# A change to a kernel

A Trainium2 kernel in raw Bass. Each change is traced through the code before it is run; then its result is given, and at the end why.

## The inputs

From the reference program:

~~~python
kernel_name = 'mk_seq_preln_d1_jaxref_r8_be47e3'
~~~

The reference program's inputs, by name, type and shape:

~~~text
L0_attn_x: float32 [2, 1024, 128]
L0_attn_Wq: float32 [128, 128]
L0_attn_bq: float32 [128]
L0_attn_Wk: float32 [128, 128]
L0_attn_bk: float32 [128]
L0_attn_Wv: float32 [128, 128]
L0_attn_bv: float32 [128]
L0_attn_Wo: float32 [128, 128]
L0_attn_bo: float32 [128]
L0_ffn_Wq: float32 [128, 128]
L0_ffn_bq: float32 [128]
L0_ffn_Wk: float32 [128, 128]
L0_ffn_bk: float32 [128]
L0_ffn_Wv: float32 [128, 128]
L0_ffn_bv: float32 [128]
L0_ffn_Wp: float32 [128, 128]
L0_ffn_bp: float32 [128]
L0_ffn_Wr: float32 [15, 128]
L0_ffn_br: float32 [15]
L0_ffn_Ws: float32 [2, 128]
L0_ffn_bs: float32 [2]
L0_ffn_temperature: float32 [16, 1, 1]
L0_ffn_query_embedding: float32 [16, 1, 8]
~~~

## The kernel

This version passes the check below. Parts that the changes do not touch are left out, as marked.

~~~python
import concourse.bass as bass
from concourse import mybir
from contextlib import ExitStack
F32 = mybir.dt.float32
BF16 = mybir.dt.bfloat16
ALU = mybir.AluOpType
ACT = mybir.ActivationFunctionType
AX = mybir.AxisListType
B, S, D, H = 2, 1024, 128, 16
DH = D // H
TILES = S // 128
HALF = 512
PAIRS = H // 2
SEGMENTS = 2 * B
ALL_PAIRS = SEGMENTS * PAIRS
NG = H - 1
TOP = 3
EPS = 1e-5
COMBOS = 6
CROWS = COMBOS * DH
MROWS = 3 * DH
MAIN_PARTS = {"q": (0, 0, 1), "k": (1, 0, 0)}
VROW = DH + 1
VPAIR = 2 * TILES * VROW
AHEAD = 4
FIRST_STEPS = (2, 1, 2, 1, 2, 1, 2, 1)
W_COLS = {}
_at = 0
for _name, _n in (("q1", D), ("k1", D), ("v1", D), ("o1", D), ("q2", D), ("k2", D), ("v2", D),
                  ("p2", D + NG + 2), ("ident", D), ("same_head", D)):
    W_COLS[_name] = (_at, _at + _n)
    _at += _n
W_WIDTH = _at
COLS = ["bq1", "bk1", "bq2", "bk2", "qe", "temp"]
R_COLS = {}
# ... lines 36 to 38 left out
    _at += _n
R_WIDTH = _at
OUTW = D + NG + 2
EXTRA = {}
def _plan():
    def put(at, kind, g, n):
        EXTRA[at] = (kind, g, n)
    for at, kind, n in (((1, 0), "t", 0), ((1, 1), "t", 1), ((1, 2), "q", 0), ((1, 3), "q", 1),
                        ((1, 6), "k", 0), ((1, 7), "k", 1), ((2, 0), "v", 0), ((2, 1), "v", 1)):
        put(at, kind, 1, n)
    for b in range(B):
        p = PAIRS * (b + 1) + 1
        for s, kind, n in ((1, "y", 0), (2, "y", 1), (8, "t", 0), (9, "t", 1), (10, "q", 0), (11, "q", 1),
                           (14, "n", 0), (15, "n", 1), (16, "k", 0), (17, "k", 1), (18, "v", 0), (19, "v", 1)):
            put((p + s // TILES, s % TILES), kind, b if kind == "y" else B + b, n)
    for n in range(3):
        put((ALL_PAIRS - 1, n + 1), "z", 0, n)
_plan()
SUMS_STEP, SUMS_AT = 6, [PAIRS, 2 * PAIRS, ALL_PAIRS - 2]
TURN_STEP = 5
def later(p, s, steps):
    return (p + (s + steps) // TILES, (s + steps) % TILES)
def extra_at(p, s):
    return [EXTRA[p, s]] if isinstance(p, int) and (p, s) in EXTRA else []
def extras_before(p, s=0):
    return sum(at < (p, s) for at in EXTRA)
# ... lines 65 to 67 left out
def moe_attention_program(nc, x, wmat, wcol, wrow, out, qc, kc, os_, rs_):
    ctx = ExitStack()
    with ctx:
        def sb(name, shape, dt=F32):
            return ctx.enter_context(nc.sbuf_tensor(name, shape, dt))
        def sem(name):
            return ctx.enter_context(nc.semaphore(name))
        X = sb("X", [128, B, TILES, D])
        W = sb("W", [128, W_WIDTH])
        C = sb("C", [128, len(COLS)])
        R = sb("R", [128, R_WIDTH])
# ... lines 79 to 84 left out
        stats = sb("stats", [128, TILES, 6])
        mv = sb("mv", [128, TILES, 2])
        var = sb("var", [128, TILES])
        half_neg = sb("half_neg", [128, TILES])
        rstd = sb("rstd", [128, TILES])
        neg_mean = sb("neg_mean", [128, TILES])
        shift = sb("shift", [128, TILES])
        XN = sb("XN", [128, TILES, D])
        XNT = sb("XNT", [128, S])
        QT = sb("QT", [128, S])
        QR = sb("QR", [128, S])
        KR = sb("KR", [128, S])
        QB = sb("QB", [128, 3, S], BF16)
        KB = sb("KB", [128, 3, S], BF16)
        SQ = sb("SQ", [128, S])
        N2 = sb("N2", [128, S])
        LN2 = sb("LN2", [128, S])
        Y = sb("Y", [128, S])
        VA = sb("VA", [128, ALL_PAIRS, VPAIR])
        STQ = sb("STQ", [128, 2, 2, S], BF16)
        STK = sb("STK", [128, 2, S], BF16)
        MXQ = sb("MXQ", [128, 2, 2, S], BF16)
        MXK = sb("MXK", [128, 2, S], BF16)
        VR = sb("VR", [128, 2, VPAIR])
        NM = sb("NM", [128, 2, 2 * TILES])
        NB = sb("NB", [2 * TILES, 2, 2, 128], BF16)
        PT = sb("PT", [128, 2, 4, HALF])
        E = sb("E", [128, 2, HALF])
        ON = sb("ON", [128, S])
        DEN = sb("DEN", [128, S])
        DC = sb("DC", [128, 128])
        RC = sb("RC", [128, 128])
        RDEN = sb("RDEN", [128, S])
        ONN = sb("ONN", [128, S])
        Z = sb("Z", [128, TILES, OUTW])
        GL = sb("GL", [128, TILES, NG + 2])
        GE = sb("GE", [128, TILES, NG + 2])
        GM = sb("GM", [128, 2, TILES])
        T8 = sb("T8", [128, TILES, 8])
        GS = sb("GS", [128, 2, TILES])
        GR = sb("GR", [128, 2, TILES])
        G3 = sb("G3", [128, 3, TILES])
        SW = sb("SW", [128, TILES, 2])
        gate = sb("gate", [128, TILES])
        ST = ctx.enter_context(nc.psum_tensor("ST", [128, 2, HALF], F32))
        MX = ctx.enter_context(nc.psum_tensor("MX", [128, 2, 2 * HALF], F32))
        PV = ctx.enter_context(nc.psum_tensor("PV", [128, HALF], F32))
        XB = ctx.enter_context(nc.psum_tensor("XB", [128, HALF], F32))
        last_bank = [ST[:, 0, :], ST[:, 1, :], XB[:, :]]
        first_bank = {("t", 0): ST[:, 0, :], ("t", 1): ST[:, 1, :], ("q", 0): MX[:, 0, 0:HALF],
                      ("q", 1): MX[:, 0, HALF:], ("k", 0): MX[:, 1, 0:HALF], ("k", 1): MX[:, 1, HALF:],
                      ("v", 0): XB[:, :], ("v", 1): PV[:, :]}
        FIRST = [("t", 0), ("t", 1), ("q", 0), ("k", 0), ("q", 1), ("k", 1), ("v", 0), ("v", 1)]
# ... lines 138 to 145 left out
        small_ready = sem("small_ready")
# ... lines 147 to 149 left out
        st_ready, exp_done = sem("st_ready"), sem("exp_done")
        mx_ready, mx_taken = sem("mx_ready"), sem("mx_taken")
        nm_first, nm_ready = sem("nm_first"), sem("nm_ready")
        pv_done, evac = sem("pv_done"), sem("evac")
        e_store = [sem(f"e_store{u}") for u in range(2)]
        first_full = sem("first_full")
        xb_full = sem("xb_full")
        stats_dve, var_ready, ln_pool = sem("stats_dve"), sem("var_ready"), sem("ln_pool")
        xn_first, xn_ready = sem("xn_first"), sem("xn_ready")
        xnt_ready = sem("xnt_ready")
        q_first, q_rest, q_second = sem("q_first"), sem("q_rest"), sem("q_second")
        k_first, k_rest, k_second = sem("k_first"), sem("k_rest"), sem("k_second")
        v_ready, sq_act, n_act = sem("v_ready"), sem("sq_act"), sem("n_act")
        q_third, k_third, q_pool = sem("q_third"), sem("k_third"), sem("q_pool")
        first_main, first_rest = sem("first_main"), sem("first_rest")
        main_stored, rest_stored = sem("main_stored"), sem("rest_stored")
        on_loaded, dc_loaded, dc_ready, rc_stored, r_loaded = (sem("on_loaded"), sem("dc_loaded"),
                                                               sem("dc_ready"), sem("rc_stored"), sem("r_loaded"))
        on_ready, last_dve = sem("on_ready"), sem("last_dve")
        biased, y_taken = sem("biased"), sem("y_taken")
        z_ready, z_taken = sem("z_ready"), sem("z_taken")
        g_dve, g_act, out_ready, out_stored = sem("g_dve"), sem("g_act"), sem("out_ready"), sem("out_stored")
        ITERATIONS = ALL_PAIRS // 2
        SPANS = [(0, 1), (1, 2), (2, 4), (4, 5), (5, 6), (6, 8), (8, 9), (9, 10), (10, 15), (15, 16)]
        def xb_use(p, s):
            return p + 1 + extras_before(p, s) + (s >= TURN_STEP)
        G_STEPS, G_BEFORE = 18, 5
        block = ctx.enter_context(nc.Block())
        def wait(eng, s, value):
            if not isinstance(value, int) or value > 0:
                eng.wait_ge(s, value)
        def store_main(eng, g, q=True):
            for c, part in enumerate(MAIN_PARTS["q" if q else "k"]):
                eng.dma_start((qc if q else kc)[c, D * g:D * (g + 1), :], QB[:, part, :] if q else KB[:, 2 - part, :])\
                   .then_inc(main_stored if g else first_main, 16)
        def store_rest(eng, g, q=True):
            scratch, B3 = (qc, QB) if q else (kc, KB)
            eng.dma_start(scratch[3:6, D * g:D * (g + 1), :].rearrange("c p t -> p c t"), B3[:, :, :])\
               .then_inc(rest_stored if g else first_rest, 16)
        MAIN, REST = 6 * 16, 2 * 16
        @block.sync
        def _(sp):
# ... lines 192 to 216 left out
            def store_result(p, u):
                for hh in range(2):
                    for qh in range(2):
                        g = 2 * hh + qh
                        sp.dma_start(os_[bass.ds(2 * p + hh, 1), qh], E[32 * g:32 * g + VROW, u, :])\
                          .then_inc(e_store[u], 16)
            def pair(p, u, first=False, left=3):
                if left >= 1:
                    if not first:
                        sp.wait_ge(pv_done, TILES * p)
                    load_scores(p + 1, 1 - u)
                if not first:
                    sp.wait_ge(evac, p)
                    store_result(p - 1, 1 - u)
                if left >= 3:
                    sp.wait_ge(mx_ready, 2 * TILES * (p + 2))
                    load_max(p + 3, 1 - u)
                if left >= 1:
                    sp.wait_ge(nm_ready, p + 2)
                    load_shift(1 - u)
# ... lines 237 to 274 left out
                with sp.Fori(4 * g + 2, 4 * g + 6) as k:
                    pair(2 * k + 1, 1)
                    pair(2 * k + 2, 0)
            for left in (2, 1, 0):
                p = ALL_PAIRS - 1 - left
                pair(p, p % 2, left=left)
            sp.wait_ge(evac, ALL_PAIRS)
            store_result(ALL_PAIRS - 1, 1)
            for b in range(B):
                sp.wait_ge(out_ready, b + 1)
                sp.dma_start(out[b * S:(b + 1) * S].rearrange("(t p) c -> p t c", p=128), X[:, b])\
                  .then_inc(out_stored, 16)
            sp.wait_ge(out_stored, 16 * B)
            sp.wait_ge(rc_stored, 16 * 3)
            for u in range(2):
                sp.wait_ge(e_store[u], ALL_PAIRS // 2 * 64)
        @block.tensor
        def _(pe):
            def maxima(pm, u, qt, it):
                if qt == 0 and isinstance(pm, int) and pm == 0:
                    pe.wait_ge(ld_first, 12 * 16)
                elif qt == 0:
                    pe.wait_ge(ld_mx[u], 64 * (it + u))
                for hh in range(2):
                    wait(pe, mx_taken, 2 * TILES * pm + 2 * qt + hh - 1)
                    for kh in range(2):
                        here = slice(kh * HALF, (kh + 1) * HALF)
                        last = nc.tensor.matmul(MX[:, hh, here], MXQ[:, u, hh, qt * 128:(qt + 1) * 128],
                                                MXK[:, u, here], start=True, stop=True)
                    last.then_inc(mx_ready, 1)
            bank_use = [None]
            def wait_bank(turned):
                if bank_use[0] is None:
                    wait(pe, nm_ready, turned)
                    return
                kind, g, n = bank_use[0]
                if kind == "q" and g >= B:
                    pe.wait_ge(sq_act, 2 * (g - B) + n + 1)
                elif kind == "n":
                    pe.wait_ge(n_act, 4 * (g - B) + n + 1)
                else:
                    reader = {"t": xnt_ready, "q": q_rest, "k": k_rest, "v": v_ready, "y": y_taken, "z": z_taken}
                    pe.wait_ge(reader[kind], 2 * g + n + 1)
                bank_use[0] = None
            def turn_maxima(pm, u):
                pe.wait_ge(mx_taken, 2 * TILES * pm + 2 * TILES)
                wait_bank(pm)
                nc.tensor.transpose(XB[0:2 * TILES, 0:128], NM[:, u, :], w["ident"]).then_inc(xb_full, 1)
# ... lines 323 to 330 left out
            def values(p, u, s):
                pe.wait_ge(exp_done, 4 * TILES * p + 4 * s + 4)
                if s == 0:
                    wait(pe, evac, p)
                for j in range(4):
                    half, hh = j // 2, j % 2
                    g = 2 * hh + half
                    v = (hh * TILES + s) * VROW
                    last = nc.tensor.matmul(PV[32 * g:32 * g + VROW, :], VR[:, u, v:v + VROW],
                                            PT[:, s % 2, j, :], start=(s == 0), stop=(s == TILES - 1))
                last.then_inc(pv_done, 1)
            def pair(p, u, it, first=False, left=2):
                pe.wait_ge(ld_st[u], 80 * it + 80)
                pe.wait_ge(ld_m[u], 64 * it + 64)
                for s in range(TILES):
                    if s == TURN_STEP and left >= 1:
                        turn_maxima(p + 1, 1 - u)
                    scores(p, u, s, 0)
                    for i, (ahead, qt) in enumerate(due(s, first)):
                        if i == 1:
                            scores(p, u, s, 1)
                        if ahead <= left:
                            maxima(p + ahead, (u + ahead) % 2, qt, it + (u + ahead) // 2)
                    if len(due(s, first)) == 1:
                        scores(p, u, s, 1)
                    if s > 0:
                        values(p, u, s - 1)
                    elif not first:
                        values(p - 1, 1 - u, TILES - 1)
                    for kind, g, n in extra_at(p, s):
                        wait_bank(min(p + 1 + (s >= TURN_STEP), ALL_PAIRS))
                        tile(kind, g, n, XB[:, :]).then_inc(xb_full, 1)
                        bank_use[0] = (kind, g, n)
            def body(it, first=False, last=False):
                pair(2 * it, 0, it, first, left=1 if last else 2)
                pair(2 * it + 1, 1, it, left=0 if last else 2)
            def tile(kind, g, n, to):
# ... lines 368 to 375 left out
                        last = nc.tensor.transpose(to[:, t * 128:(t + 1) * 128], XN[:, 4 * n + t, :], w["ident"])
# ... lines 377 to 383 left out
                        last = nc.tensor.matmul(to[:, t * 128:(t + 1) * 128], XNT[:, k * 128:(k + 1) * 128],
                                                w[f"v{layer}"], start=True, stop=True)
                elif kind == "n":
                    pe.wait_ge(sq_act, 2 * (g - B) + n + 1)
                    last = nc.tensor.matmul(to, w["same_head"], SQ[:, here], start=True, stop=True)
                elif kind == "y":
                    pe.wait_ge(on_ready, g + 1)
                    for t in range(4):
                        k = 4 * n + t
                        last = nc.tensor.matmul(to[:, t * 128:(t + 1) * 128], ONN[:, k * 128:(k + 1) * 128],
                                                w["o1"], start=True, stop=True)
                else:
                    pe.wait_ge(on_ready, B + g + 1)
                    for t in range(3 * n, min(3 * n + 3, TILES)):
                        last = nc.tensor.matmul(to[:, t % 3 * OUTW:(t % 3 + 1) * OUTW],
                                                ONN[:, t * 128:(t + 1) * 128], w["p2"], start=True, stop=True)
                return last
            pe.wait_ge(w_loaded, 48)
            pe.wait_ge(scaled, 2)
            for kind, n in FIRST:
                tile(kind, 0, n, first_bank[kind, n]).then_inc(first_full, 1)
# ... lines 405 to 412 left out
                    wait_bank(2 * lo + 1)
                    with pe.Fori(lo, hi) as it:
                        body(it)
            values(ALL_PAIRS - 1, 1, TILES - 1)
            pe.wait_ge(exp_done, 4 * TILES * ALL_PAIRS)
            for n in range(3):
                tile("z", 1, n, last_bank[n]).then_inc(z_ready, 1)
        @block.scalar
        def _(act):
            def pair(p, u, it, first=False):
                for s in range(TILES):
                    step = TILES * p + s
                    for j in range(4):
                        n = 4 * step + j
                        act.wait_ge(st_ready, n + 1)
                        if j == 0:
                            wait(act, pv_done, step - 1)
                        nc.scalar.activation(PT[:, s % 2, j, :], ST[:, j % 2, :], ACT.Exp).then_inc(exp_done, 1)
                        if s == 1 and j == 1 and not first:
                            copy_out(p, 1 - u, 64 * (it - 1 + u))
                    for name, g, n in act_extras.pop((p, s), []) if isinstance(p, int) else []:
                        act_extra(name, g, n, p, s)
# ... lines 435 to 438 left out
            def body(it, first=False):
                pair(2 * it, 0, it, first)
                pair(2 * it + 1, 1, it)
            def act_extra(name, g, n, p, s, full=None):
# ... lines 443 to 469 left out
                elif name == "q second":
                    act.wait_ge(q_rest, 2 * g + n + 1)
                    nc.scalar.copy(QB[:, 1, here], QR[:, here]).then_inc(q_second, 1)
                elif name == "k second":
                    act.wait_ge(k_rest, 2 * g + n + 1)
                    nc.scalar.copy(KB[:, 1, here], KR[:, here]).then_inc(k_second, 1)
                elif name == "n":
                    nc.scalar.copy(N2[:, here], src).then_inc(n_act, 1)
                elif name == "rsqrt":
                    r = g - B
                    act.wait_ge(n_act, 4 * r + 2)
                    nc.scalar.activation(LN2[:, :], N2[:, :], ACT.Ln).then_inc(n_act, 1)
                    act.wait_ge(n_act, 4 * r + 3)
                    nc.scalar.activation(Y[:, :], LN2[:, :], ACT.Exp, scale=-0.5).then_inc(n_act, 1)
                elif name == "gates":
                    gates(g)
            def gates(b):
                act.wait_ge(g_dve, G_STEPS * b + G_BEFORE)
                nc.scalar.activation(GE[:, :, :], GL[:, :, :], ACT.Exp).then_inc(g_act, 1)
            act.wait_ge(x_loaded[0], 16)
            act.wait_ge(ln_pool, 2)
# ... lines 491 to 506 left out
            for (p, s), (kind, g, n) in sorted(EXTRA.items()):
                after = later(p, s, 1)
                if kind in ("t", "q", "k", "n"):
                    act_extras.setdefault((p, s), []).append((kind, g, n))
                if kind == "k" or (kind == "q" and g < B):
                    act_extras.setdefault(after, []).append((kind + " second", g, n))
                if kind == "n" and n == 1:
                    act_extras.setdefault(after, []).append(("rsqrt", g, n))
                if kind == "z" and n == 2:
                    act_extras.setdefault(after, []).append(("gates", g, n))
            for lo, hi in SPANS:
# ... lines 518 to 526 left out
        def _(dve):
            def maximum(pm, u, qt):
                for hh in range(2):
                    dve.wait_ge(mx_ready, 2 * TILES * pm + 2 * qt + hh + 1)
                    c = hh * TILES + qt
                    nc.vector.tensor_reduce(NM[:, u, c:c + 1], MX[:, hh, :], AX.X, ALU.max, negate=True)\
                      .then_inc(mx_taken, 1)
            def split_maxima(pm, u, stored, use):
                dve.wait_ge(xb_full, use + 1)
                wait(dve, ld_m[u], stored)
                nc.vector.tensor_copy(NB[:, u, 0, :], XB[0:2 * TILES, 0:128]).then_inc(nm_first, 1)
                dve.wait_ge(nm_first, pm + 1)
                nc.vector.tensor_tensor(NB[:, u, 1, :], XB[0:2 * TILES, 0:128], NB[:, u, 0, :], ALU.subtract)\
                  .then_inc(nm_ready, 1)
            def pair(p, u, it, extras, left=2, first=False):
                for s in range(TILES):
                    if s == TURN_STEP and left >= 1:
                        split_maxima(p + 1, 1 - u, 64 * (it + u), p + 1 + extras)
                    for ahead, qt in due(s, first):
                        if ahead <= left:
                            maximum(p + ahead, (u + ahead) % 2, qt)
                    for kind, g, n in norm_steps.get((p, s), []) if isinstance(p, int) else []:
                        if kind == "stats":
                            token_stats(g, g - B, n)
                        else:
                            norm(g)
                    if s == SUMS_STEP and isinstance(p, int) and p in SUMS_AT:
                        reciprocals(SUMS_AT.index(p))
                    for kind, g, n in extra_at(p, s):
                        use = xb_use(p, s)
                        extras += 1
                        if kind in ("q", "k", "v", "y", "z"):
                            dve_extra(kind, g, n, XB[:, :], use)
                        if kind == "z" and n == 2:
                            gates(0)
            def body(it, extras, first=False, last=False):
                pair(2 * it, 0, it, extras, left=1 if last else 2, first=first)
                if isinstance(it, int):
                    extras = extras_before(2 * it + 1)
                pair(2 * it + 1, 1, it, extras, left=0 if last else 2)
            def dve_extra(kind, g, n, src, use=None, full=None):
                layer = 1 if g < B else 2
                here = slice(n * HALF, (n + 1) * HALF)
                if kind in ("q", "k"):
                    if kind == "q" and layer == 2:
                        return
                    dve.wait_ge(q_first if kind == "q" else k_first, 2 * g + n + 1)
                    rest, part = (QR, QB[:, 0, here]) if kind == "q" else (KR, KB[:, 2, here])
                    bias = qbias[:, :] if kind == "q" else col[f"bk{layer}"]
                    nc.vector.scalar_tensor_tensor(rest[:, here], src, bias, part, ALU.add, ALU.subtract)\
                      .then_inc(q_rest if kind == "q" else k_rest, 1)
                    return
                if full is None:
                    dve.wait_ge(xb_full, use + 1)
                else:
                    dve.wait_ge(first_full, full + 1)
                if kind == "v":
                    for t in range(4):
                        where = VA[:, PAIRS * g:PAIRS * (g + 1), :]\
                            .rearrange("p j (e k d) -> p j e k d", e=2, k=TILES)[:, :, :, 4 * n + t, 0:DH]\
                            .rearrange("p j e d -> p (j e) d")
                        last = nc.vector.tensor_tensor(
                            where, src[:, t * 128:(t + 1) * 128].rearrange("p (h d) -> p h d", d=DH),
                            row[f"bv{layer}"].rearrange("p (h d) -> p h d", d=DH), ALU.add)
                    last.then_inc(v_ready, 1)
                elif kind == "y":
                    dve.wait_ge(biased, g + 1)
                    Xh = X[:, g, 4 * n:4 * n + 4, :].rearrange("p t c -> p (t c)")
                    nc.vector.tensor_tensor(Xh, src, Xh, ALU.add).then_inc(y_taken, 1)
                elif kind == "z":
                    take_z(n, src)
            def take_z(n, src):
                m = min(3, TILES - 3 * n)
                return nc.vector.tensor_copy(Z[:, 3 * n:3 * n + m, :],
                                             src[:, 0:m * OUTW].rearrange("p (t c) -> p t c", t=m))\
                         .then_inc(z_taken, 1)
# ... lines 603 to 620 left out
            def gates(b):
                steps = [0]
                def then(ins):
                    steps[0] += 1
                    ins.then_inc(g_dve, 1)
                    dve.wait_ge(g_dve, G_STEPS * b + steps[0])
                if b == 1:
                    for n in range(3):
                        dve.wait_ge(z_ready, n + 1)
                        take_z(n, last_bank[n])
                dve.wait_ge(z_taken, 3 * b + 3)
                then(nc.vector.tensor_tensor(GL[:, :, :], Z[:, :, D:OUTW],
                                             row["brs"].unsqueeze(1).to_broadcast([128, TILES, NG + 2]), ALU.add))
                part = [slice(0, NG), slice(NG, NG + 2)]
                for i in range(2):
                    then(nc.vector.tensor_reduce(GM[:, i, :], GL[:, :, part[i]], AX.X, ALU.max))
                for i in range(2):
                    n = part[i].stop - part[i].start
                    then(nc.vector.tensor_tensor(GL[:, :, part[i]], GL[:, :, part[i]],
                                                 GM[:, i, :].unsqueeze(2).to_broadcast([128, TILES, n]),
                                                 ALU.subtract))
                assert steps[0] == G_BEFORE
                dve.wait_ge(g_act, b + 1)
                for t in range(TILES):
                    last = nc.vector.max(T8[:, t, :], GE[:, t, 0:NG])
                then(last)
                for i in range(2):
                    then(nc.vector.tensor_reduce(GS[:, i, :], GE[:, :, part[i]], AX.X, ALU.add))
                then(nc.vector.reciprocal(GR[:, :, :], GS[:, :, :]))
                then(nc.vector.tensor_reduce(G3[:, 0, :], T8[:, :, 0:TOP], AX.X, ALU.add))
                then(nc.vector.tensor_tensor(G3[:, 0, :], G3[:, 0, :], GR[:, 0, :], ALU.mult))
                then(nc.vector.tensor_tensor(SW[:, :, :], GE[:, :, part[1]],
                                             GR[:, 1, :].unsqueeze(2).to_broadcast([128, TILES, 2]), ALU.mult))
                then(nc.vector.tensor_tensor(G3[:, 1, :], SW[:, :, 0], SW[:, :, 1], ALU.add))
                then(nc.vector.tensor_tensor(G3[:, 1, :], G3[:, 1, :], SW[:, :, 0], ALU.mult))
                then(nc.vector.tensor_tensor(G3[:, 2, :], G3[:, 0, :], SW[:, :, 1], ALU.mult))
                then(nc.vector.tensor_scalar(G3[:, 1, :], G3[:, 1, :], 2.0, None, ALU.mult))
                then(nc.vector.tensor_scalar(G3[:, 2, :], G3[:, 2, :], 2.0 * TOP, None, ALU.mult))
                then(nc.vector.tensor_tensor(gate[:, :], G3[:, 1, :], G3[:, 2, :], ALU.add))
                dve.wait_ge(biased, B + b + 1)
                for t in range(TILES):
                    last = nc.vector.scalar_tensor_tensor(X[:, b, t, :], Z[:, t, 0:D], gate[:, t:t + 1],
                                                          X[:, b, t, :], ALU.mult, ALU.add)
                last.then_inc(out_ready, 1)
                assert steps[0] == G_STEPS, steps[0]
# ... lines 666 to 679 left out
            for full, (kind, n) in enumerate(FIRST):
                if kind in ("q", "k"):
                    dve_extra(kind, 0, n, first_bank[kind, n], full=full)
            dve.wait_ge(ones_ready, 1)
            for full, (kind, n) in enumerate(FIRST):
                if kind == "v":
                    dve_extra(kind, 0, n, first_bank[kind, n], full=full)
            nc.vector.memset(STQ[:].bitcast(F32), 0.0).then_inc(fill_ready, 1)
            for qt in range(TILES):
                maximum(0, 0, qt)
            split_maxima(0, 0, 0, 0)
            nc.vector.memset(PV[:, :], 0.0).then_inc(pv_zero, 1)
            dve.wait_ge(small_act, 2)
            nc.vector.scalar_tensor_tensor(head_scale[:, :], col["temp"], 0.0, soft[:, 2:3], ALU.max, ALU.add)\
              .then_inc(small_ready, 1)
# ... lines 695 to 711 left out
                else:
                    with dve.Fori(lo, hi) as it:
                        body(it, extras)
            dve.wait_ge(on_loaded, 3 * 32 + 64)
            nc.vector.reciprocal(RDEN[:, :], DEN[:, :]).then_inc(last_dve, 1)
            dve.wait_ge(last_dve, 1)
            nc.vector.tensor_tensor(ONN[:, :], ON[:, :], RDEN[:, :], ALU.mult).then_inc(on_ready, 1)
            gates(1)
        @block.gpsimd
        def _(pool):
            nc.gpsimd.memset(VA[:, :, :], 1.0).then_inc(ones_ready, 1)
            def norm(g, b):
                pool.wait_ge(var_ready, 2 * g + 1)
                if g == 1:
                    pool.wait_ge(xn_first, TILES)
                elif g > 1:
                    pool.wait_ge(xn_ready, g - 1)
                nc.gpsimd.tensor_tensor(rstd[:, :], var[:, :], half_neg[:, :], ALU.pow).then_inc(ln_pool, 1)
                pool.wait_ge(ln_pool, 2 * g + 1)
                pool.wait_ge(var_ready, 2 * g + 2)
                nc.gpsimd.tensor_tensor(shift[:, :], neg_mean[:, :], rstd[:, :], ALU.mult).then_inc(ln_pool, 1)
                if g == 0:
                    return
# ... lines 735 to 746 left out
            def store(g, q):
                store_main(pool, g, q)
                store_rest(pool, g, q)
            def queries2(g):
                k = [9 * (g - B)]
                def then(ins):
                    k[0] += 1
                    ins.then_inc(q_pool, 1)
                    pool.wait_ge(q_pool, k[0])
                pool.wait_ge(n_act, 4 * (g - B) + 4)
                then(nc.gpsimd.tensor_tensor(LN2[:, :], Y[:, :], Y[:, :], ALU.mult))
                then(nc.gpsimd.tensor_tensor(LN2[:, :], LN2[:, :], N2[:, :], ALU.mult))
                then(nc.gpsimd.tensor_scalar(LN2[:, :], LN2[:, :], -0.5, 1.5, ALU.mult, ALU.add))
                then(nc.gpsimd.tensor_tensor(Y[:, :], Y[:, :], LN2[:, :], ALU.mult))
                then(nc.gpsimd.tensor_tensor(QT[:, :], QT[:, :], Y[:, :], ALU.mult))
                then(nc.gpsimd.tensor_scalar(QT[:, :], QT[:, :], col["qe"], head_scale[:, :], ALU.add, ALU.mult))
                then(nc.gpsimd.tensor_scalar(QB[:, 0, :], QT[:, :], 1.0, 1.0, ALU.mult, ALU.mult))
                then(nc.gpsimd.tensor_tensor(QR[:, :], QT[:, :], QB[:, 0, :], ALU.subtract))
                then(nc.gpsimd.tensor_scalar(QB[:, 1, :], QR[:, :], 1.0, 1.0, ALU.mult, ALU.mult))
                nc.gpsimd.tensor_tensor(QB[:, 2, :], QR[:, :], QB[:, 1, :], ALU.subtract).then_inc(q_third, 1)
                pool.wait_ge(q_third, g + 1)
# ... lines 768 to 774 left out
            def reload(e):
                for u in range(2):
                    pool.wait_ge(e_store[u], 256 * e + 256)
                wait(pool, on_ready, e)
                for qh in range(2):
                    here = slice(qh * HALF, (qh + 1) * HALF)
                    src = os_[H * e:H * (e + 1), qh]
                    pool.dma_start(ON[:, here], src[:, 0:DH, :]).then_inc(on_loaded, 16)
                    if e == SEGMENTS - 1:
                        pool.dma_start(DEN[:, here], src[:, DH:VROW, :].to_broadcast([H, DH, HALF]))\
                            .then_inc(on_loaded, 16)
            def divide(e):
                heads = slice(H * e, H * (e + 1))
                pool.dma_start(DC[:, :], os_[heads, :, DH, :].rearrange("h a (k n) -> (h a) k n", n=128))\
                    .then_inc(dc_loaded, 16)
                pool.wait_ge(dc_ready, e + 1)
                pool.dma_start(rs_[heads].rearrange("h (k n) -> (h k) n", n=128), RC[:, :]).then_inc(rc_stored, 16)
                pool.wait_ge(rc_stored, 16 * e + 16)
                pool.dma_start(RDEN[:, :], rs_[heads].unsqueeze(1).to_broadcast([H, DH, S])).then_inc(r_loaded, 16)
                pool.wait_ge(r_loaded, 16 * e + 16)
                pool.wait_ge(on_loaded, 32 * e + 32)
                nc.gpsimd.tensor_tensor(ONN[:, :], ON[:, :], RDEN[:, :], ALU.mult).then_inc(on_ready, 1)
# ... lines 797 to 816 left out
                store(B + b, False)
            reload(2)
            divide(2)
            reload(3)
_INS = ["x", "wmat", "wcol", "wrow"]
def kernel(**inputs):
    import numpy as np
# ... lines 824 to 827 left out
    L2 = {n: a["L0_ffn_" + n] for n in ("Wq", "bq", "Wk", "bk", "Wv", "bv", "Wp", "bp", "Wr", "br", "Ws", "bs",
                                         "temperature", "query_embedding")}
    f = np.float32
    eye = np.eye(D, dtype=f)
    heads = np.kron(np.eye(H, dtype=f), np.ones((DH, DH), f))
    arrays = {
        "x": np.ascontiguousarray(L1["x"].reshape(B * S, D)),
        "wmat": np.ascontiguousarray(np.concatenate(
            [L1["Wq"].T, L1["Wk"].T, L1["Wv"].T, L1["Wo"].T, L2["Wq"].T, L2["Wk"].T, L2["Wv"].T,
             L2["Wp"].T, L2["Wr"].T, L2["Ws"].T, eye, heads], axis=1)),
        "wcol": np.ascontiguousarray(np.stack(
            [L1["bq"], L1["bk"], L2["bq"], L2["bk"], L2["query_embedding"].reshape(D),
             np.repeat(L2["temperature"].reshape(H), DH)], axis=1)),
# ... lines 841 to 844 left out
    args = [nc.dram_tensor(n, arrays[n].shape, F32, kind="ExternalInput").ap() for n in _INS]
    args.append(nc.dram_tensor("out", (B * S, D), F32, kind="ExternalOutput").ap())
    args.append(nc.dram_tensor("q_parts", (COMBOS, SEGMENTS * D, S), BF16).ap())
    args.append(nc.dram_tensor("k_parts", (COMBOS, SEGMENTS * D, S), BF16).ap())
    args.append(nc.dram_tensor("head_sums", (SEGMENTS * H, 2, VROW, HALF), F32).ap())
    args.append(nc.dram_tensor("reciprocals", (SEGMENTS * H, S), F32).ap())
# ... lines 851 to 854 left out
~~~

## The check

Each version is built for the chip and then run in the instruction-level simulator with its race detector on. The run must end, and the outputs must be finite and agree with the reference within bounds. A version can fail by a data race, a semaphore race, a deadlock, NaN or inf, wrong values, a read of memory that it has not written, or a refusal by the build. The simulator fills memory that was never written with NaN and refuses most reads of bytes that still belong to an earlier tile.

## Change 1, to the kernel above

~~~diff
--- before.py
+++ after.py
@@ -27,7 +27,7 @@
 W_COLS = {}
 _at = 0
 for _name, _n in (("q1", D), ("k1", D), ("v1", D), ("o1", D), ("q2", D), ("k2", D), ("v2", D),
-                  ("p2", D + NG + 2), ("ident", D), ("same_head", D)):
+                  ("p2", D + NG + 2), ("ident", D), ("heads", H), ("sums", 4)):
     W_COLS[_name] = (_at, _at + _n)
     _at += _n
 W_WIDTH = _at
@@ -39,6 +39,7 @@
     _at += _n
 R_WIDTH = _at
 OUTW = D + NG + 2
+LAST = D - 2 * DH
 EXTRA = {}
 def _plan():
     def put(at, kind, g, n):
@@ -48,8 +49,9 @@
         put(at, kind, 1, n)
     for b in range(B):
         p = PAIRS * (b + 1) + 1
-        for s, kind, n in ((1, "y", 0), (2, "y", 1), (8, "t", 0), (9, "t", 1), (10, "q", 0), (11, "q", 1),
-                           (14, "n", 0), (15, "n", 1), (16, "k", 0), (17, "k", 1), (18, "v", 0), (19, "v", 1)):
+        for s, kind, n in ((2, "y", 0), (3, "y", 1), (9, "t", 0), (10, "t", 1), (11, "q", 0), (12, "q", 1),
+                           (14, "n", 0), (15, "k", 0), (16, "k", 1), (18, "v", 0), (19, "v", 1),
+                           (22, "r", 0), (23, "r", 1)):
             put((p + s // TILES, s % TILES), kind, b if kind == "y" else B + b, n)
     for n in range(3):
         put((ALL_PAIRS - 1, n + 1), "z", 0, n)
@@ -85,7 +87,7 @@
         stats = sb("stats", [128, TILES, 6])
         mv = sb("mv", [128, TILES, 2])
         var = sb("var", [128, TILES])
-        half_neg = sb("half_neg", [128, TILES])
+        half_neg = sb("half_neg", [128, TILES * H])
         rstd = sb("rstd", [128, TILES])
         neg_mean = sb("neg_mean", [128, TILES])
         shift = sb("shift", [128, TILES])
@@ -97,9 +99,9 @@
         QB = sb("QB", [128, 3, S], BF16)
         KB = sb("KB", [128, 3, S], BF16)
         SQ = sb("SQ", [128, S])
-        N2 = sb("N2", [128, S])
-        LN2 = sb("LN2", [128, S])
-        Y = sb("Y", [128, S])
+        N2 = sb("N2", [128, TILES * H])
+        RN = sb("RN", [128, TILES * H])
+        RH = sb("RH", [128, S])
         VA = sb("VA", [128, ALL_PAIRS, VPAIR])
         STQ = sb("STQ", [128, 2, 2, S], BF16)
         STK = sb("STK", [128, 2, S], BF16)
@@ -115,6 +117,8 @@
         DC = sb("DC", [128, 128])
         RC = sb("RC", [128, 128])
         RDEN = sb("RDEN", [128, S])
+        WL = sb("WL", [128, 2, 2 * OUTW])
+        RS = sb("RS", [128, TILES, 2])
         ONN = sb("ONN", [128, S])
         Z = sb("Z", [128, TILES, OUTW])
         GL = sb("GL", [128, TILES, NG + 2])
@@ -130,7 +134,8 @@
         MX = ctx.enter_context(nc.psum_tensor("MX", [128, 2, 2 * HALF], F32))
         PV = ctx.enter_context(nc.psum_tensor("PV", [128, HALF], F32))
         XB = ctx.enter_context(nc.psum_tensor("XB", [128, HALF], F32))
-        last_bank = [ST[:, 0, :], ST[:, 1, :], XB[:, :]]
+        last_bank = [XB[:, :], MX[:, 0, 0:HALF], MX[:, 0, HALF:]]
+        pair_bank = [ST[:, 0, :], ST[:, 1, :], MX[:, 1, 0:HALF], MX[:, 1, HALF:], PV[:, :], *last_bank]
         first_bank = {("t", 0): ST[:, 0, :], ("t", 1): ST[:, 1, :], ("q", 0): MX[:, 0, 0:HALF],
                       ("q", 1): MX[:, 0, HALF:], ("k", 0): MX[:, 1, 0:HALF], ("k", 1): MX[:, 1, HALF:],
                       ("v", 0): XB[:, :], ("v", 1): PV[:, :]}
@@ -160,12 +165,17 @@
         q_first, q_rest, q_second = sem("q_first"), sem("q_rest"), sem("q_second")
         k_first, k_rest, k_second = sem("k_first"), sem("k_rest"), sem("k_second")
         v_ready, sq_act, n_act = sem("v_ready"), sem("sq_act"), sem("n_act")
+        rn_ready, q_normed = sem("rn_ready"), sem("q_normed")
         q_third, k_third, q_pool = sem("q_third"), sem("k_third"), sem("q_pool")
         first_main, first_rest = sem("first_main"), sem("first_rest")
         main_stored, rest_stored = sem("main_stored"), sem("rest_stored")
         on_loaded, dc_loaded, dc_ready, rc_stored, r_loaded = (sem("on_loaded"), sem("dc_loaded"),
                                                                sem("dc_ready"), sem("rc_stored"), sem("r_loaded"))
-        on_ready, last_dve = sem("on_ready"), sem("last_dve")
+        on_ready = sem("on_ready")
+        wl_zero, wl_loaded = sem("wl_zero"), sem("wl_loaded")
+        last_loaded = [sem(f"last_loaded{half}") for half in range(2)]
+        last_inverse, last_ready = sem("last_inverse"), sem("last_ready")
+        pair_ready, rs_ready, pair_added = sem("pair_ready"), sem("rs_ready"), sem("pair_added")
         biased, y_taken = sem("biased"), sem("y_taken")
         z_ready, z_taken = sem("z_ready"), sem("z_taken")
         g_dve, g_act, out_ready, out_stored = sem("g_dve"), sem("g_act"), sem("out_ready"), sem("out_stored")
@@ -275,19 +285,30 @@
                 with sp.Fori(4 * g + 2, 4 * g + 6) as k:
                     pair(2 * k + 1, 1)
                     pair(2 * k + 2, 0)
+            sp.wait_ge(wl_zero, 1)
+            for hh in range(2):
+                for half in range(2):
+                    at, head = 32 * (2 * hh + half), DH * (H - 2 + hh)
+                    sp.dma_start(WL[at:at + DH, half, hh * OUTW:(hh + 1) * OUTW],
+                                 wmat[head:head + DH, W_COLS["p2"][0]:W_COLS["p2"][1]]).then_inc(wl_loaded, 16)
             for left in (2, 1, 0):
                 p = ALL_PAIRS - 1 - left
                 pair(p, p % 2, left=left)
-            sp.wait_ge(evac, ALL_PAIRS)
-            store_result(ALL_PAIRS - 1, 1)
+            sp.wait_ge(on_ready, SEGMENTS - 1)
+            for u in range(2):
+                sp.wait_ge(e_store[u], 64 * (ALL_PAIRS // 2 - u))
+            heads = slice(H * (SEGMENTS - 1), H * SEGMENTS - 2)
+            for qh in range(2):
+                here = slice(qh * HALF, (qh + 1) * HALF)
+                sp.dma_start(DEN[0:LAST, here], os_[heads, qh, DH:VROW, :].to_broadcast([H - 2, DH, HALF]))\
+                  .then_inc(last_loaded[qh], 16)
+                sp.dma_start(ON[0:LAST, here], os_[heads, qh, 0:DH, :]).then_inc(last_loaded[qh], 16)
             for b in range(B):
                 sp.wait_ge(out_ready, b + 1)
                 sp.dma_start(out[b * S:(b + 1) * S].rearrange("(t p) c -> p t c", p=128), X[:, b])\
                   .then_inc(out_stored, 16)
             sp.wait_ge(out_stored, 16 * B)
             sp.wait_ge(rc_stored, 16 * 3)
-            for u in range(2):
-                sp.wait_ge(e_store[u], ALL_PAIRS // 2 * 64)
         @block.tensor
         def _(pe):
             def maxima(pm, u, qt, it):
@@ -311,7 +332,9 @@
                 if kind == "q" and g >= B:
                     pe.wait_ge(sq_act, 2 * (g - B) + n + 1)
                 elif kind == "n":
-                    pe.wait_ge(n_act, 4 * (g - B) + n + 1)
+                    pe.wait_ge(n_act, g - B + 1)
+                elif kind == "r":
+                    pe.wait_ge(q_normed, 2 * (g - B) + n + 1)
                 else:
                     reader = {"t": xnt_ready, "q": q_rest, "k": k_rest, "v": v_ready, "y": y_taken, "z": z_taken}
                     pe.wait_ge(reader[kind], 2 * g + n + 1)
@@ -384,8 +407,16 @@
                         last = nc.tensor.matmul(to[:, t * 128:(t + 1) * 128], XNT[:, k * 128:(k + 1) * 128],
                                                 w[f"v{layer}"], start=True, stop=True)
                 elif kind == "n":
-                    pe.wait_ge(sq_act, 2 * (g - B) + n + 1)
-                    last = nc.tensor.matmul(to, w["same_head"], SQ[:, here], start=True, stop=True)
+                    pe.wait_ge(sq_act, 2 * (g - B) + 2)
+                    for t in range(TILES):
+                        last = nc.tensor.matmul(to[:, t * H:(t + 1) * H], SQ[:, t * 128:(t + 1) * 128], w["heads"],
+                                                start=True, stop=True)
+                elif kind == "r":
+                    pe.wait_ge(rn_ready, g - B + 1)
+                    for t in range(4):
+                        k = 4 * n + t
+                        last = nc.tensor.matmul(to[:, t * 128:(t + 1) * 128], RH[:, k * D:(k + 1) * D], w["ident"],
+                                                start=True, stop=True)
                 elif kind == "y":
                     pe.wait_ge(on_ready, g + 1)
                     for t in range(4):
@@ -393,10 +424,15 @@
                         last = nc.tensor.matmul(to[:, t * 128:(t + 1) * 128], ONN[:, k * 128:(k + 1) * 128],
                                                 w["o1"], start=True, stop=True)
                 else:
-                    pe.wait_ge(on_ready, B + g + 1)
+                    rows = D if g == 0 else LAST
+                    if g == 0:
+                        pe.wait_ge(on_ready, B + 1)
                     for t in range(3 * n, min(3 * n + 3, TILES)):
+                        if g == 1:
+                            pe.wait_ge(last_ready, 1 + t // 4)
                         last = nc.tensor.matmul(to[:, t % 3 * OUTW:(t % 3 + 1) * OUTW],
-                                                ONN[:, t * 128:(t + 1) * 128], w["p2"], start=True, stop=True)
+                                                ONN[0:rows, t * 128:(t + 1) * 128], w["p2"][0:rows],
+                                                start=True, stop=True)
                 return last
             pe.wait_ge(w_loaded, 48)
             pe.wait_ge(scaled, 2)
@@ -413,10 +449,21 @@
                     wait_bank(2 * lo + 1)
                     with pe.Fori(lo, hi) as it:
                         body(it)
-            values(ALL_PAIRS - 1, 1, TILES - 1)
-            pe.wait_ge(exp_done, 4 * TILES * ALL_PAIRS)
+            wait_bank(ALL_PAIRS)
             for n in range(3):
                 tile("z", 1, n, last_bank[n]).then_inc(z_ready, 1)
+            values(ALL_PAIRS - 1, 1, TILES - 1)
+            pe.wait_ge(wl_loaded, 64)
+            pe.wait_ge(evac, ALL_PAIRS)
+            for t in range(TILES):
+                nc.tensor.matmul(pair_bank[0][:, 2 * (OUTW + t):2 * (OUTW + t + 1)], E[:, 1, t % 4 * 128:(t % 4 + 1) * 128],
+                                 w["sums"][:, t // 4 * 2:t // 4 * 2 + 2], start=True, stop=True)\
+                  .then_inc(pair_ready, 1)
+            for t in range(TILES):
+                if t >= 5:
+                    pe.wait_ge(z_taken, 3 + t - 4)
+                nc.tensor.matmul(pair_bank[t][:, 0:2 * OUTW], E[:, 1, t % 4 * 128:(t % 4 + 1) * 128],
+                                 WL[:, t // 4, :], start=True, stop=True).then_inc(pair_ready, 1)
         @block.scalar
         def _(act):
             def pair(p, u, it, first=False):
@@ -474,13 +521,8 @@
                     act.wait_ge(k_rest, 2 * g + n + 1)
                     nc.scalar.copy(KB[:, 1, here], KR[:, here]).then_inc(k_second, 1)
                 elif name == "n":
-                    nc.scalar.copy(N2[:, here], src).then_inc(n_act, 1)
-                elif name == "rsqrt":
-                    r = g - B
-                    act.wait_ge(n_act, 4 * r + 2)
-                    nc.scalar.activation(LN2[:, :], N2[:, :], ACT.Ln).then_inc(n_act, 1)
-                    act.wait_ge(n_act, 4 * r + 3)
-                    nc.scalar.activation(Y[:, :], LN2[:, :], ACT.Exp, scale=-0.5).then_inc(n_act, 1)
+                    wait(act, rn_ready, g - B)
+                    nc.scalar.copy(N2[:, :], src[:, 0:TILES * H]).then_inc(n_act, 1)
                 elif name == "gates":
                     gates(g)
             def gates(b):
@@ -510,8 +552,6 @@
                     act_extras.setdefault((p, s), []).append((kind, g, n))
                 if kind == "k" or (kind == "q" and g < B):
                     act_extras.setdefault(after, []).append((kind + " second", g, n))
-                if kind == "n" and n == 1:
-                    act_extras.setdefault(after, []).append(("rsqrt", g, n))
                 if kind == "z" and n == 2:
                     act_extras.setdefault(after, []).append(("gates", g, n))
             for lo, hi in SPANS:
@@ -555,7 +595,7 @@
                     for kind, g, n in extra_at(p, s):
                         use = xb_use(p, s)
                         extras += 1
-                        if kind in ("q", "k", "v", "y", "z"):
+                        if kind in ("q", "k", "v", "y", "z", "r"):
                             dve_extra(kind, g, n, XB[:, :], use)
                         if kind == "z" and n == 2:
                             gates(0)
@@ -593,6 +633,8 @@
                     dve.wait_ge(biased, g + 1)
                     Xh = X[:, g, 4 * n:4 * n + 4, :].rearrange("p t c -> p (t c)")
                     nc.vector.tensor_tensor(Xh, src, Xh, ALU.add).then_inc(y_taken, 1)
+                elif kind == "r":
+                    nc.vector.tensor_tensor(QT[:, here], src, QT[:, here], ALU.mult).then_inc(q_normed, 1)
                 elif kind == "z":
                     take_z(n, src)
             def take_z(n, src):
@@ -624,11 +666,10 @@
                     steps[0] += 1
                     ins.then_inc(g_dve, 1)
                     dve.wait_ge(g_dve, G_STEPS * b + steps[0])
-                if b == 1:
-                    for n in range(3):
-                        dve.wait_ge(z_ready, n + 1)
-                        take_z(n, last_bank[n])
-                dve.wait_ge(z_taken, 3 * b + 3)
+                if b == 0:
+                    dve.wait_ge(z_taken, 3)
+                else:
+                    dve.wait_ge(pair_added, 2 * TILES)
                 then(nc.vector.tensor_tensor(GL[:, :, :], Z[:, :, D:OUTW],
                                              row["brs"].unsqueeze(1).to_broadcast([128, TILES, NG + 2]), ALU.add))
                 part = [slice(0, NG), slice(NG, NG + 2)]
@@ -685,6 +726,7 @@
                 if kind == "v":
                     dve_extra(kind, 0, n, first_bank[kind, n], full=full)
             nc.vector.memset(STQ[:].bitcast(F32), 0.0).then_inc(fill_ready, 1)
+            nc.vector.memset(WL[:, :, :], 0.0).then_inc(wl_zero, 1)
             for qt in range(TILES):
                 maximum(0, 0, qt)
             split_maxima(0, 0, 0, 0)
@@ -712,10 +754,33 @@
                 else:
                     with dve.Fori(lo, hi) as it:
                         body(it, extras)
-            dve.wait_ge(on_loaded, 3 * 32 + 64)
-            nc.vector.reciprocal(RDEN[:, :], DEN[:, :]).then_inc(last_dve, 1)
-            dve.wait_ge(last_dve, 1)
-            nc.vector.tensor_tensor(ONN[:, :], ON[:, :], RDEN[:, :], ALU.mult).then_inc(on_ready, 1)
+            for half in range(2):
+                here = slice(half * HALF, (half + 1) * HALF)
+                dve.wait_ge(last_loaded[half], 32)
+                nc.vector.reciprocal(RDEN[0:LAST, here], DEN[0:LAST, here]).then_inc(last_inverse, 1)
+                dve.wait_ge(last_inverse, half + 1)
+                nc.vector.tensor_tensor(ONN[0:LAST, here], ON[0:LAST, here], RDEN[0:LAST, here], ALU.mult)\
+                  .then_inc(last_ready, 1)
+            for n in range(3):
+                dve.wait_ge(z_ready, n + 1)
+                take_z(n, last_bank[n])
+            dve.wait_ge(pair_ready, TILES)
+            nc.vector.reciprocal(RS[:, :, :], pair_bank[0][:, 2 * OUTW:2 * (OUTW + TILES)]
+                                 .rearrange("p (t h) -> p t h", h=2)).then_inc(rs_ready, 1)
+            dve.wait_ge(rs_ready, 1)
+            dve.wait_ge(z_taken, 6)
+            for i in range(TILES + 1):
+                for hh in range(2):
+                    t = i - hh
+                    if not 0 <= t < TILES:
+                        continue
+                    if hh == 0:
+                        dve.wait_ge(pair_ready, TILES + t + 1)
+                    else:
+                        dve.wait_ge(pair_added, max(1, 2 * t))
+                    nc.vector.scalar_tensor_tensor(Z[:, t, :], pair_bank[t][:, hh * OUTW:(hh + 1) * OUTW],
+                                                   RS[:, t, hh:hh + 1], Z[:, t, :], ALU.mult, ALU.add)\
+                      .then_inc(pair_added, 1)
             gates(1)
         @block.gpsimd
         def _(pool):
@@ -726,7 +791,7 @@
                     pool.wait_ge(xn_first, TILES)
                 elif g > 1:
                     pool.wait_ge(xn_ready, g - 1)
-                nc.gpsimd.tensor_tensor(rstd[:, :], var[:, :], half_neg[:, :], ALU.pow).then_inc(ln_pool, 1)
+                nc.gpsimd.tensor_tensor(rstd[:, :], var[:, :], half_neg[:, 0:TILES], ALU.pow).then_inc(ln_pool, 1)
                 pool.wait_ge(ln_pool, 2 * g + 1)
                 pool.wait_ge(var_ready, 2 * g + 2)
                 nc.gpsimd.tensor_tensor(shift[:, :], neg_mean[:, :], rstd[:, :], ALU.mult).then_inc(ln_pool, 1)
@@ -748,17 +813,18 @@
                 store_main(pool, g, q)
                 store_rest(pool, g, q)
             def queries2(g):
-                k = [9 * (g - B)]
+                k = [5 * (g - B)]
                 def then(ins):
                     k[0] += 1
                     ins.then_inc(q_pool, 1)
                     pool.wait_ge(q_pool, k[0])
-                pool.wait_ge(n_act, 4 * (g - B) + 4)
-                then(nc.gpsimd.tensor_tensor(LN2[:, :], Y[:, :], Y[:, :], ALU.mult))
-                then(nc.gpsimd.tensor_tensor(LN2[:, :], LN2[:, :], N2[:, :], ALU.mult))
-                then(nc.gpsimd.tensor_scalar(LN2[:, :], LN2[:, :], -0.5, 1.5, ALU.mult, ALU.add))
-                then(nc.gpsimd.tensor_tensor(Y[:, :], Y[:, :], LN2[:, :], ALU.mult))
-                then(nc.gpsimd.tensor_tensor(QT[:, :], QT[:, :], Y[:, :], ALU.mult))
+                pool.wait_ge(n_act, g - B + 1)
+                then(nc.gpsimd.tensor_tensor(RN[:, :], N2[:, :], half_neg[:, :], ALU.pow))
+                nc.gpsimd.tensor_scalar(RH[:, :].rearrange("p (k d) -> p k d", d=DH),
+                                        RN[:, :].unsqueeze(2).to_broadcast([128, TILES * H, DH]),
+                                        1.0, 1.0, ALU.mult, ALU.mult).then_inc(rn_ready, 1)
+                pool.wait_ge(q_normed, 2 * (g - B) + 2)
+                pool.wait_ge(small_ready, 4)
                 then(nc.gpsimd.tensor_scalar(QT[:, :], QT[:, :], col["qe"], head_scale[:, :], ALU.add, ALU.mult))
                 then(nc.gpsimd.tensor_scalar(QB[:, 0, :], QT[:, :], 1.0, 1.0, ALU.mult, ALU.mult))
                 then(nc.gpsimd.tensor_tensor(QR[:, :], QT[:, :], QB[:, 0, :], ALU.subtract))
@@ -780,9 +846,6 @@
                     here = slice(qh * HALF, (qh + 1) * HALF)
                     src = os_[H * e:H * (e + 1), qh]
                     pool.dma_start(ON[:, here], src[:, 0:DH, :]).then_inc(on_loaded, 16)
-                    if e == SEGMENTS - 1:
-                        pool.dma_start(DEN[:, here], src[:, DH:VROW, :].to_broadcast([H, DH, HALF]))\
-                            .then_inc(on_loaded, 16)
             def divide(e):
                 heads = slice(H * e, H * (e + 1))
                 pool.dma_start(DC[:, :], os_[heads, :, DH, :].rearrange("h a (k n) -> (h a) k n", n=128))\
@@ -817,7 +880,6 @@
                 store(B + b, False)
             reload(2)
             divide(2)
-            reload(3)
 _INS = ["x", "wmat", "wcol", "wrow"]
 def kernel(**inputs):
     import numpy as np
@@ -829,12 +891,16 @@
                                          "temperature", "query_embedding")}
     f = np.float32
     eye = np.eye(D, dtype=f)
-    heads = np.kron(np.eye(H, dtype=f), np.ones((DH, DH), f))
+    heads = np.kron(np.eye(H, dtype=f), np.ones((DH, 1), f))
+    sums = np.zeros((D, 2, 2), f)
+    for hh in range(2):
+        for half in range(2):
+            sums[32 * (2 * hh + half) + DH, half, hh] = 1
     arrays = {
         "x": np.ascontiguousarray(L1["x"].reshape(B * S, D)),
         "wmat": np.ascontiguousarray(np.concatenate(
             [L1["Wq"].T, L1["Wk"].T, L1["Wv"].T, L1["Wo"].T, L2["Wq"].T, L2["Wk"].T, L2["Wv"].T,
-             L2["Wp"].T, L2["Wr"].T, L2["Ws"].T, eye, heads], axis=1)),
+             L2["Wp"].T, L2["Wr"].T, L2["Ws"].T, eye, heads, sums.reshape(D, 4)], axis=1)),
         "wcol": np.ascontiguousarray(np.stack(
             [L1["bq"], L1["bk"], L2["bq"], L2["bk"], L2["query_embedding"].reshape(D),
              np.repeat(L2["temperature"].reshape(H), DH)], axis=1)),
~~~

### Trace

1. The diff, hunk by hunk.
- `W_COLS`: `same_head` (128 columns) gives way to `heads` (16) and `sums` (4). `LAST` = 112.
- `_plan`: extras move, one "n" instead of two, new "r" at s = 22, 23. All use `XB`.
- SBUF: `half_neg`, `N2`, `RN` are [128,128], `RH` [128,1024], `WL` [128,2,290], `RS` [128,8,2]. `LN2` and `Y` go.
- PSUM: `last_bank` = XB, MX0 low, MX0 high. `pair_bank` lists all eight banks, `ST[:, 0, :]` first.
- Semaphores: `rn_ready`, `q_normed`, `wl_zero`, `wl_loaded`, `last_loaded`, `last_inverse`, `last_ready`, `pair_ready`, `rs_ready`, `pair_added`.
- SP: four loads of `WL`, no store of pair 31, loads of `DEN` and `ON` rows 0:112.
- PE: `wait_bank` for "n" and "r", new tiles, "z" over 112 rows, a tail of 16 matmuls on `E[:, 1]`.
- ACT: one `N2` copy, "rsqrt" removed.
- DVE: "r" multiply, `gates` waits, `WL` memset, new tail.
- Pool: `pow`, `RH` broadcast, `reload(3)` removed.
- Host: `heads` [128,16], `sums` [128,4].

2. Plan placement. For b = 0, p = 9, so s = 2..23 lands on (9,2)..(11,7). For b = 1 it lands on (17,2)..(19,7). Are those pairs unrolled? Spans (4,5),(5,6) cover pairs 8..11 and (8,9),(9,10) cover 16..19, so they are. No extra falls on `TURN_STEP` 5, since s = 5, 13 and 21 are unused. After "r",1 at (11,7), `wait_bank(2 * lo + 1)` before the `Fori` waits `q_normed` ≥ 2, which the DVE multiply supplies. The placing of `norm_steps` is left out.

3. The "n" chain. PE waits `sq_act` ≥ 2 (g = 2) or 4 (g = 3) and writes `XB[:, 0:128]` in eight slices of 16. ACT copies once per g, so `n_act` goes 1, 2. `wait_bank` and Pool both wait `g - B + 1`, which matches. Can the g = 3 copy overwrite `N2` under Pool's `pow`? `wait(act, rn_ready, g - B)` = 1 comes after that read. The write of `half_neg` and ACT's wait on `xb_full` are left out.

4. The "r" chain. Pool's `then(...)` waits `q_pool` before `RN` is broadcast into `RH`. PE waits `rn_ready`, and `RH[:, k*128:(k+1)*128]` against `ident` gives [head-dim, token], the layout of `QT`. DVE waits `xb_full` and reads one PSUM and one SBUF input, which is legal. Pool waits `q_normed` ≥ 2 or 4 before touching `QT`, and that wait also precedes the g = 3 rewrite of `RN` and `RH`. The `then` calls number 1 + 4 = 5, which agrees with `k = [5 * (g - B)]`. The increments behind `small_ready` ≥ 4 are partly left out.

5. `WL`. The DVE memset raises `wl_zero` to 1 and SP waits for it. The four DMAs fill partitions 0:8, 32:40, 64:72, 96:104 from `wmat` rows 112:120 and 120:128. They give 4 × 16 = 64, and PE waits `wl_loaded` ≥ 64. Row 32g+8 stays zero, so the sum row drops out of the product.

6. SP tail. Slot 0 stores pairs 0, 2, .., 30: 16 × 64 = 1024. Slot 1 stores 1, .., 29: 15 × 64 = 960. The wait `64 * (16 - u)` gives 1024 and 960, both exact. Heads 48:62 are 14 × 8 = 112 rows, all stored. `on_ready` ≥ 3 follows `divide(2)`, the last reader of `ON` and `RDEN`. Each `last_loaded[qh]` gets two DMAs and DVE waits the full 32. With `reload(3)` go Pool's waits on `e_store` and `on_ready`, which these SP waits replace.

7. Does moving "z",1 ahead of `values(31, 1, 7)` close a cycle? PE needs `last_ready`, which needs SP's loads, which need `evac` ≥ 31. That copy is made at pair 31, s = 1. DVE first finishes `gates(0)`, whose `g_act` comes at (31,4), from scores PE has already issued. No link needs the last `values`, so no cycle forms.

8. Banks of "z",1. `wait_bank(ALL_PAIRS)` holds ("z",0,2) and waits `z_taken` ≥ 3, which frees XB. MX0 was last read by `maximum`. `turn_maxima(31)` waited `mx_taken` ≥ 16·31 + 16 = 512, the full count. `last_ready` is 1 for t = 0..3 and 2 for t = 4..7, matching the halves of `ONN[0:112]`.

9. Banks of the PE tail. `values(31, 1, 7)` waits `exp_done` ≥ 32·31 + 32 = 1024, so both ST banks are free of ACT. `evac` ≥ 32 frees PV and orders the read of `E[:, 1]`. Whether `copy_out` writes all 128 partitions of `E` is left out. For t = 5, 6, 7 the waits are `z_taken` ≥ 4, 5, 6, the three `take_z` of XB, MX0 low and MX0 high in that order. These hold.

10. Bank `ST[:, 0, :]` in the tail. The first loop writes `pair_bank[0][:, 2*(OUTW+t):...]`, columns 290:292 up to 304:306, and raises `pair_ready` to 8. The second loop starts at t = 0 with `matmul(pair_bank[t][:, 0:2 * OUTW], ...)`, columns 0:290 of the same 512-column bank, on all 128 partitions. Its only wait stands under `if t >= 5`. DVE runs `dve.wait_ge(pair_ready, TILES)` and then `reciprocal(RS, pair_bank[0][:, 290:306])`.

11. Is the reciprocal ordered against that ninth matmul? DVE's wait for 8 is met when the eighth matmul completes, and the ninth follows with nothing holding it. PE never waits on `rs_ready`. DVE waits `pair_ready` ≥ 9 only after the reciprocal. The `z_taken` waits come later on PE and concern other banks. The Trainium skill, "PSUM — Partial Sum Buffer", states that a TensorE write and a VectorE read in one bank and quadrant collide even on disjoint columns, and that the guard must go by bank, not by address. `start=True` clears bits only, so the sums themselves survive. What remains is an unordered pair of accesses to one bank, and both are released by the same eighth matmul.

12. The accumulate loop. The order is (0,h0) = 1, (1,h0) = 2, (0,h1) = 3, (2,h0) = 4, and so on to (7,h1) = 16. The h0 step of tile t ends at count `max(1, 2t)`, which h1 waits for. `gates(1)` waits 16 = `2 * TILES`. `pair_ready` ≥ 9 + t covers bank t, `z_taken` ≥ 6 covers `Z`, and `rs_ready` covers `RS`.

13. Operands and space. Matmul outputs are 2, 16, 128, 145 and 290 columns, each inside one bank. A contraction over 112 partitions from partition 0 is legal. The new Pool instructions touch SBUF only. SBUF use shrinks, as 12 KiB of `N2`, `LN2`, `Y` become 5 KiB plus about 2.8 KiB of new tiles.

14. Weighing. Counts, shapes and the reordered tail close on printed lines. The open finding is steps 10 and 11: DVE's read of `ST[:, 0, 290:306]` against PE's write of `ST[:, 0, 0:290]`, with no ordering on any schedule. Nothing earlier in the printed lines fails. The version would pass only if the detector compared bytes and not banks. The forecast is a PSUM bank conflict reported as a data race.

Verdict before the run: it fails with a data race (chance of passing: 20 in 100).

### Result

The version failed with a data race.

~~~text
PsumBankConflict: PSUM bank conflict (core 0): DVE READ(ST) and the earlier PE WRITE(ST) both use PSUM bank 0, partitions 0-31, and nothing orders them: the earlier instruction is PE instruction #3257 and engine DVE is only synchronized with PE instructions through #3256.
Prior Instruction I-5070 :  PE Matmult out=[dt.float32@ST_set:[[1024, 128], [1, 290]]] in=[dt.float32@WL_set:[[580, 128], [1, 290]], dt.float32@E_set+512:[[1024, 128], [1, 128]]] start_tensor_calc=True stop_tensor_calc=True tile_size=(128, 128) tile_position=(0, 0)  update:S[pair_ready]++1
Current Instruction I-8625 : DVE Reciprocal wait:S[pair_ready]>=8 out=[dt.float32@RS_set:[[16, 128], [1, 16]]] in=[dt.float32@ST_set+290:[[1024, 128], [1, 16]]]  update:S[rs_ready]++1
~~~

## Trying a fix

Steps 10 and 11 found this fault: PE #3257 is the ninth tail matmul, on `ST` columns 0:290, against DVE's `reciprocal` at `ST_set+290`, synchronized only through #3256. PE needs a wait on `rs_ready` before its second loop reuses PSUM bank 0.

~~~diff
--- before.py
+++ after.py
@@ -460,4 +460,5 @@
                                  w["sums"][:, t // 4 * 2:t // 4 * 2 + 2], start=True, stop=True)\
                   .then_inc(pair_ready, 1)
+            pe.wait_ge(rs_ready, 1)
             for t in range(TILES):
                 if t >= 5:
~~~

The `reciprocal` raises `rs_ready` on completion, so the ninth matmul now follows its read. The wait closes no cycle: `reciprocal` needs `z_ready` 3 and `pair_ready` 8, both supplied by earlier PE work, and its other inputs come from SP. No count or space changes. Later banks are guarded by `mx_taken`, `evac`, `exp_done` and `z_taken`. What remains is a hidden fault in the last accumulation or in `copy_out`, which is left out, or a wrong value. Chance of passing: 88 in 100.

The patched version passed the check.

The run confirms that one wait closes the reported pair, and the check found no second fault; the patched version was not run on a chip. The patch cures the fault. It gives up the overlap of all eight `WL` matmuls with the reciprocal, though t = 1..7 use other banks. Sums in `pair_bank[3]`, with the wait at t = 3, would leave t = 0..2 free. That was not run.

## Why change 1 failed

The deciding rule comes from the Trainium skill, "PSUM — Partial Sum Buffer": a TensorE write and a VectorE read in one bank and quadrant collide even on disjoint columns, so the guard goes by bank and quadrant, or simply by bank.

Before the change, the tail wrote each `last_bank` entry with one "z" tile. DVE read it after `z_ready`, and PE wrote nothing more.

A chip would be harmed where the two overlap in time: status 1004 and mostly wrong read data, here `RS` (not run).

The trace in hindsight. Steps 10 and 11 decided it: they named both instructions, their columns, the count of 8 and the bank rule. The result settles step 14's doubt: between two engines in PSUM the detector compares banks and quadrants, not bytes. Steps 2, 3, 4 and 9 rested partly on left-out lines (`norm_steps`, the `half_neg` write, ACT's `xb_full` wait, `small_ready`, `copy_out` filling `E`), as did step 7's placing of the `evac` increment. The patched version differs from the failing one only by one PE wait in the tail, so the check finds no fault in those places. The trace named no second fault, and the run showed none.

To carry over. When a change packs a small result into spare columns of a PSUM bank that a later matmul also writes in the same quadrant, check that this matmul is ordered after the reader's completion, directly or through other waits, or that the reader is ordered after the matmul. Disjoint columns in one bank and quadrant do not separate two engines.
